# A change to a kernel

A Trainium2 kernel in Tile. Each change is traced through the code before it is run; then its result is given, and at the end why.

## The inputs

From the reference program:

~~~python
kernel_name = 'mk_gnn_resnorm_d2_gnn_r8_4ca959'
~~~

The reference program's inputs, by name, type and shape:

~~~text
x: float32 [1250, 512]
src: int32 [40000]
dst: int32 [40000]
edge_attr_64: float32 [40000, 64]
L0_gnn_ln1_g: float32 [512]
L0_gnn_ln1_b: float32 [512]
L0_gnn_Wl: float32 [512, 512]
L0_gnn_Wr: float32 [512, 512]
L0_gnn_att: float32 [8, 64]
L0_gnn_gat_bias: float32 [512]
L0_gnn_ln2_g: float32 [512]
L0_gnn_ln2_b: float32 [512]
L0_gnn_W1: float32 [512, 2048]
L0_gnn_b1: float32 [2048]
L0_gnn_W2: float32 [2048, 512]
L0_gnn_b2: float32 [512]
L1_gnn_W_e: float32 [64, 512]
L1_gnn_b_e: float32 [512]
L1_gnn_W1: float32 [512, 1024]
L1_gnn_b1: float32 [1024]
L1_gnn_g1: float32 [1024]
L1_gnn_beta1: float32 [1024]
L1_gnn_W2: float32 [1024, 512]
L1_gnn_b2: float32 [512]
L1_gnn_g2: float32 [512]
L1_gnn_beta2: float32 [512]
L1_gnn_eps: float32 []
~~~

## The kernel

This version passes the check below. Parts that the changes do not touch are left out, as marked.

~~~python
from contextlib import ExitStack
import concourse.bass as bass
import concourse.tile as tile
from concourse import mybir
from concourse._compat import with_exitstack
F32 = mybir.dt.float32
BF16 = mybir.dt.bfloat16
I32 = mybir.dt.int32
AF = mybir.ActivationFunctionType
OP = mybir.AluOpType
AX = mybir.AxisListType
PSUM = bass.MemoryType.PSUM
DRAM = bass.MemoryType.DRAM
P = 128
N = 1250
D = 512
HEADS = 8
CH = D // HEADS
E = 40000
ED = 64
FF = 4 * D
KD = D // P
NB = 10
PN = [128] * 9 + [98]
# ... lines 25 to 32 left out
BIG = 1e30
# ... lines 34 to 36 left out
def general_path(ctx, tc, x, src, dst, edge_attr, ln1_g, ln1_b, Wl, Wr, att, gat_bias,
# ... lines 38 to 41 left out
    def after(ins, others, why):
        for o in others:
            tc.add_manual_dep(ins.ins, o.ins.name, sync_dep, reason=why)
# ... lines 45 to 48 left out
        tc.declare_no_dep(s.ins, group=group, reason="rows are unique")
# ... lines 50 to 52 left out
    def gather(rows, table, idx):
        return nc.gpsimd.indirect_dma_start(
            out=rows, out_offset=None, in_=table,
            in_offset=bass.IndirectOffsetOnAxis(ap=idx, axis=0))
    dram = ctx.enter_context(tc.tile_pool(name="dram", bufs=1, space=DRAM))
    xl_t = dram.tile([N, D], F32, name="xl_t")
# ... lines 59 to 62 left out
    xb_t = dram.tile([N, D], F32, name="xb_t")
    agg_t = dram.tile([N, D], F32, name="agg_t")
    aggc_t = dram.tile([NT, D], F32, name="aggc_t")
    const = ctx.enter_context(tc.tile_pool(name="const", bufs=1))
# ... lines 67 to 69 left out
    def row(ap, n, name, pool=const):
        t = pool.tile([P, n], F32, name=name)
        nc.sync.dma_start(t, bass.AP(tensor=ap.tensor, offset=ap.offset, ap=[[0, P], [1, n]]))
        return t
    jp = const.tile([P, P], I32, name="jp")
    nc.gpsimd.iota(jp, pattern=[[1, P]], base=0, channel_multiplier=-1)
    ident = const.tile([P, P], F32, name="ident")
    nc.vector.tensor_scalar(ident, jp, 0.0, None, op0=OP.is_equal)
# ... lines 78 to 80 left out
    nc.vector.tensor_scalar(lower, jp, 0.0, None, op0=OP.is_lt)
    upper = const.tile([P, P], F32, name="upper")
    nc.vector.tensor_scalar(upper, jp, 0.0, None, op0=OP.is_gt)
    shift = const.tile([P, P], F32, name="shift")
    nc.vector.tensor_scalar(shift, jp, 1.0, None, op0=OP.is_equal)
    ones = const.tile([P, 1], F32, name="ones")
    nc.vector.memset(ones, 1.0)
    ln_eps = const.tile([P, 1], F32, name="ln_eps")
# ... lines 89 to 93 left out
    first = const.tile([P, 3], F32, name="first")
# ... lines 95 to 99 left out
    be_b = row(b_e, D, "be_b")
    eps1 = row(eps, 1, "eps1")
    nc.vector.tensor_scalar(eps1, eps1, 1.0, None, op0=OP.add)
    cols = const.tile([P, 52], F32, name="cols")
    with tc.tile_pool(name="colsp", bufs=1) as cp, tc.tile_pool(name="colsq", bufs=1, space=PSUM) as cq:
        rows = cp.tile([52, P], F32, name="rows")
        at = 0
# ... lines 107 to 109 left out
        pt = cq.tile([P, 52], F32, name="pt")
# ... lines 111 to 114 left out
    def row_stats(pool, mv, b, t):
        st = pool.tile([P, 6], F32, name="st", bufs=3)
# ... lines 117 to 119 left out
        nc.scalar.activation(rs, var, AF.Sqrt, bias=ln_eps)
        nc.vector.reciprocal(rs, rs)
    with tc.tile_pool(name="fillp", bufs=1) as fp:
# ... lines 123 to 134 left out
    with ExitStack() as s1:
        wp = s1.enter_context(tc.tile_pool(name="wp", bufs=1))
        np_ = s1.enter_context(tc.tile_pool(name="np", bufs=2))
        nq = s1.enter_context(tc.tile_pool(name="nq", bufs=1, space=PSUM))
        wl = wp.tile([P, KD, D], F32, name="wl")
        nc.sync.dma_start(wl, Wl.rearrange("(k p) d -> p k d", p=P))
        wr = wp.tile([P, KD, D], F32, name="wr")
        nc.sync.dma_start(wr, Wr.rearrange("(k p) d -> p k d", p=P))
# ... lines 143 to 149 stand in the diff
        s_i = sp.tile([EP, ET], I32, name="s_i")
        nc.sync.dma_start(s_i, src.rearrange("(p t) -> p t", p=EP))
        d_f = sp.tile([EP, ET], F32, name="d_f")
        nc.vector.tensor_copy(d_f, d_i)
        hi_i = sp.tile([EP, ET], I32, name="hi_i")
        nc.vector.tensor_scalar(hi_i, d_i, LOB, None, op0=OP.arith_shift_right)
        lo_i = sp.tile([EP, ET], I32, name="lo_i")
# ... lines 157 to 195 left out
                    same = sw.tile([EP, EP], BF16, name="same")
# ... lines 197 to 216 left out
        mv = np_.tile([P, NB, 2], F32, name="mv", bufs=1)
# ... lines 218 to 220 left out
        rs = np_.tile([P, NB], F32, name="rs", bufs=1)
# ... lines 222 to 229 left out
            pt = nq.tile([P, KD, P], F32, name="pt1")
            for k in range(KD):
                nc.tensor.transpose(pt[:, k, :pn], h[:pn, k * P:(k + 1) * P], ident[:pn, :pn])
            hT = np_.tile([P, KD, P], F32, name="hT")
            nc.scalar.copy(hT[:, :, :pn], pt[:, :, :pn])
            for w, table in ((wl, xl_t), (wr, xr_t)):
                pm = nq.tile([P, D], F32, name="pm")
                for k in range(KD):
                    nc.tensor.matmul(pm[:pn], hT[:, k, :pn], w[:, k, :], start=(k == 0), stop=(k == KD - 1))
                o = np_.tile([P, D], F32, name="xo", bufs=3)
# ... lines 240 to 246 left out
    G = 8
# ... lines 248 to 251 left out
        ep = s2.enter_context(tc.tile_pool(name="ep", bufs=2))
# ... lines 253 to 276 left out
            pb = psum.tile([P, 4, P], F32, name="pb")
# ... lines 278 to 290 left out
                xr = ep.tile([P, 4, D], F32, name="xr", bufs=3)
# ... lines 292 to 301 left out
            pd = eq.tile([G * HEADS, P], F32, name="pd", tag="ptr")
# ... lines 303 to 357 left out
    x1 = ffx.tile([P, NB, D], F32, name="x1")
    mv = ffx.tile([P, NB, 2], F32, name="mv3")
# ... lines 360 to 392 left out
        begin = mp.tile([1, NT], F32, name="begin")
# ... lines 394 to 419 left out
            pa = mq.tile([P, D], F32, name="pa")
# ... lines 421 to 437 left out
            den = mw.tile([P, 2, HEADS], F32, name="den")
            nc.vector.tensor_mul(den[:pn, 0, :], w[:pn, 0, :], tb[:pn, D:D + HEADS])
            nc.vector.tensor_mul(den[:pn, 1, :], w[:pn, 1, :], sm[:pn, 0:HEADS])
            rd = mw.tile([P, HEADS], F32, name="rd")
# ... lines 442 to 460 left out
        rs = mp.tile([P, NB], F32, name="rs3")
        inverse_std(rs, mv[:, :, 1])
        mv2 = mp.tile([P, NB, 2], F32, name="mv4")
# ... lines 464 to 480 left out
                pu = hq.tile([P, 512], F32, name="pu", bufs=3)
# ... lines 482 to 488 left out
                py = hq.tile([P, D], F32, name="py")
# ... lines 490 to 503 left out
            xb = mw.tile([P, D], F32, name="xb")
# ... lines 505 to 507 left out
    vp = ctx.enter_context(tc.tile_pool(name="vp", bufs=1))
    v1 = vp.tile([P, KD, 2 * D], F32, name="v1")
    nc.sync.dma_start(v1, V1.rearrange("(k p) f -> p k f", p=P))
    v2 = vp.tile([P, 2 * KD, D], F32, name="v2")
# ... lines 512 to 516 left out
        we = fp.tile([P, D], F32, name="we", bufs=1)
# ... lines 518 to 521 left out
            ea = fp.tile([P, 4, ED], F32, name="ea")
# ... lines 523 to 552 left out
    with ExitStack() as s5:
        lp = s5.enter_context(tc.tile_pool(name="lp", bufs=1))
        lw = s5.enter_context(tc.tile_pool(name="lw", bufs=3))
        lq = s5.enter_context(tc.tile_pool(name="lq", bufs=2, space=PSUM))
# ... lines 557 to 560 left out
        hT = lp.tile([P, KD, N], F32, name="hT5")
# ... lines 562 to 578 left out
        def layer(src_t, nk, w, nf, bias, gain, beta, name):
            z = lp.tile([P, nf, N], F32, name=name)
            mv = lp.tile([P, nf, 2], F32, name=name + "mv")
            for f in range(nf):
                st = lw.tile([P, 3, 6], F32, name="st5")
# ... lines 584 to 602 left out
        mv = lp.tile([P, NB, 2], F32, name="mv6")
        nc.vector.memset(mv, 0.0)
        for b in range(NB):
# ... lines 606 to 609 left out
            xv = x_sb[:pn, b, :]
            nc.vector.tensor_add(xv, xv, pt[:pn])
            row_stats(lw, mv, b, xv)
        rs = lp.tile([P, NB], F32, name="rs6")
        inverse_std(rs, mv[:, :, 1])
        for b in range(NB):
            pn = PN[b]
            o = lw.tile([P, D], F32, name="o6")
# ... lines 618 to 630 stand in the diff
def parts(k, most):
    n = -(-k // most)
    cut = [k * i // n for i in range(n + 1)]
    return [(a, b - a) for a, b in zip(cut, cut[1:])]
@with_exitstack
def gnn_kernel(ctx, tc, x, src, dst, edge_attr, ln1_g, ln1_b, Wl, Wr, att, gat_bias,
               ln2_g, ln2_b, W1, b1, W2, b2, W_e, b_e, V1, c1, g1, beta1, V2, c2, g2, beta2,
# ... lines 638 to 640 left out
    no_sync = mybir.DependencyInfo(mybir.DependencyClass.NoSync, mybir.DependencyReason.DATA)
    def after(ins, others, why):
        for o in others:
            tc.add_manual_dep(ins.ins, o.ins.name, sync_dep, reason=why)
# ... lines 645 to 648 left out
        tc.declare_no_dep(s.ins, group=group, reason="rows are unique")
        tc.add_to_no_dep_group(group, s.ins)
        return s
    def gather(rows, table, idx):
        return nc.gpsimd.indirect_dma_start(
            out=rows, out_offset=None, in_=table,
            in_offset=bass.IndirectOffsetOnAxis(ap=idx, axis=0))
    dram = ctx.enter_context(tc.tile_pool(name="dram", bufs=1, space=DRAM))
    xl_t = dram.tile([N + 1, XW], F32, name="xl_t")
    hn_t = dram.tile([N, D], F32, name="hn_t")
    xx_t = dram.tile([N, 2 * D], F32, name="xx_t")
    tab_t = dram.tile([NP, 4], F32, name="tab_t")
    const = ctx.enter_context(tc.tile_pool(name="const", bufs=1))
    def row(ap, n, name, pool=const):
        t = pool.tile([P, n], F32, name=name)
        nc.sync.dma_start(t, bass.AP(tensor=ap.tensor, offset=ap.offset, ap=[[0, P], [1, n]]))
        return t
    jp = const.tile([P, P], I32, name="jp")
    nc.gpsimd.iota(jp, pattern=[[1, P]], base=0, channel_multiplier=-1)
    ident = const.tile([P, P], F32, name="ident")
    nc.vector.tensor_scalar(ident, jp, 0.0, None, op0=OP.is_equal)
    ones = const.tile([P, P], F32, name="ones")
    nc.vector.memset(ones, 1.0)
    ln_eps = const.tile([P, 1], F32, name="ln_eps")
    nc.vector.memset(ln_eps, LN_EPS)
    def inverse_std(rs, var):
        nc.scalar.activation(rs, var, AF.Sqrt, bias=ln_eps[:rs.shape[0]])
        nc.vector.reciprocal(rs, rs)
    def row_stats(pool, mv, t):
        st = pool.tile([P, 6], F32, name="st", bufs=3)
        n = t.shape[0]
        nc.vector.bn_stats(st[:n], t)
        nc.vector.bn_aggr(mv, st[:n])
    v_i = const.tile([P, NB], I32, name="v_i")
    v_c = const.tile([P, NB], I32, name="v_c")
    w_i = const.tile([P, NB], I32, name="w_i")
# ... lines 685 to 690 stand in the diff
        kq = s0.enter_context(tc.tile_pool(name="kq", bufs=1, space=PSUM))
        d_i = kp.tile([EP, ET], I32, name="d_i")
        nc.sync.dma_start(d_i, dst.rearrange("(p t) -> p t", p=EP))
        d2_i = kp.tile([EP, ET], I32, name="d2_i")
        nc.vector.memset(d2_i, float(1 << 20))
# ... lines 696 to 700 left out
        wl = kp.tile([P, KD, D + HEADS], F32, name="wl")
        nc.sync.dma_start(wl[:, :, 0:D], Wl.rearrange("(k p) d -> p k d", p=P))
        att_b = row(att, D, "att_b", kp)
        rows = kp.tile([68, P], F32, name="rows")
        at = 0
        for v, n in ((b1, 16), (c1, 8), (g1, 8), (beta1, 8), (c2, 4), (g2, 4), (beta2, 4),
# ... lines 707 to 712 stand in the diff
            hp = s1.enter_context(tc.tile_pool(name="hp", bufs=1))
            lo_i = hp.tile([EP, ET], I32, name="lo_i")
            hi_i = hp.tile([EP, ET], I32, name="hi_i")
            nc.vector.tensor_scalar(hi_i, d_i, LOB, None, op0=OP.arith_shift_right)
            nc.vector.tensor_scalar(lo_i, d_i, LO - 1, None, op0=OP.bitwise_and)
# ... lines 718 to 730 left out
            pt = kq.tile([P, 68], F32, name="pt", tag="s")
# ... lines 732 to 745 left out
        lw = s0.enter_context(tc.tile_pool(name="lw", bufs=2))
        lq = s0.enter_context(tc.tile_pool(name="lq", bufs=2, space=PSUM))
# ... lines 748 to 751 left out
        mv = lw.tile([P, NB, 2], F32, name="mv", bufs=1)
# ... lines 753 to 755 left out
        rs = lw.tile([P, NB], F32, name="rs", bufs=1)
# ... lines 757 to 763 left out
        def project():
            hT = kp.tile([P, KD, N], F32, name="hT")
            zero = kp.tile([1, HEADS, CX], F32, name="zero")
            nc.vector.memset(zero, 0.0)
            nc.vector.memset(zero[:, :, CH:], -BIG)
            nc.sync.dma_start(xl_t[N:N + 1, :], zero.rearrange("p h c -> p (h c)"))
            for n0, nn in NCH:
                blocks = range(n0 // P, (n0 + nn + P - 1) // P)
                for k in range(KD):
                    pt = lq.tile([P, 512], F32, name="pt1")
                    for b in blocks:
                        pn = PN[b]
                        nc.tensor.transpose(pt[:, b * P - n0:b * P - n0 + pn], hn[:pn, b, k * P:(k + 1) * P],
                                            ident[:pn, :pn])
                    nc.scalar.activation(hT[:, k, n0:n0 + nn], pt[:, :nn], AF.Identity,
                                         scale=cols[:, 52 + k:53 + k], bias=cols[:, 56 + k:57 + k])
                for b in blocks:
                    pn = PN[b]
                    ns = slice(b * P, b * P + pn)
                    o = lw.tile([P, HEADS, CX], F32, name="xo", bufs=3)
                    pm = lq.tile([P, D], F32, name="pm", bufs=1)
                    ps = lq.tile([P, HEADS], F32, name="ps", bufs=1)
# ... lines 786 to 795 stand in the diff
            for j in range(2):
                nc.tensor.matmul(pl[32 * q:32 * q + 32, j, :], cv[:, j, :], hsel[:, q, :], start=True, stop=True)
        rec = kp.tile([P, NB, 4], F32, name="rec")
        nc.vector.memset(rec, 0.0)
        nc.vector.tensor_copy(rec[:, :, 0:2], pl.rearrange("p j b -> p b j"))
        nid = kp.tile([P, NB], F32, name="nid")
# ... lines 802 to 821 left out
        puts = [scatter(tab_t, rank_i[:, b:b + 1], rec[:, b, :], NP - 1, "tab") for b in range(NB)]
        xx = kp.tile([P, NB, D], F32, name="xx")
        for j, (o, vec) in enumerate(((xx, gatb_b), (x_sb, b2_b))):
            for b0, b1_ in ((0, 3), (3, 6), (6, 9), (9, 10)):
                pn = PN[b0]
                nc.vector.tensor_tensor(o[:pn, b0:b1_, :], x_sb[:pn, b0:b1_, :],
                                        vec[:pn, None, :].to_broadcast([pn, b1_ - b0, D]), op=OP.add)
            cs = slice(j * D, j * D + D)
            nc.sync.dma_start(xx_t[0:1152, cs].rearrange("(b p) d -> p b d", p=P), o[:, 0:9, :])
            nc.sync.dma_start(xx_t[1152:N, cs], o[:PN[9], 9, :])
# ... lines 832 to 837 stand in the diff
        first = kp.tile([P, NB], F32, name="first")
# ... lines 839 to 845 stand in the diff
        s_n = kp.tile([P, KS], I32, name="s_n")
        src_v = src.rearrange("(e o) -> e o", o=1)
        for b in range(NB):
            gather(s_n[:, KO[b]:KO[b] + KB[b]], src_v, w_i[:, b:b + 1])
        kk = kp.tile([P, KS], F32, name="kk")
# ... lines 851 to 854 left out
        for b in range(NB):
            ks = slice(KO[b], KO[b] + KB[b])
            nc.vector.tensor_scalar(kk[:, ks], kk[:, ks], skip[:, b:b + 1], None, op0=OP.subtract)
            nc.vector.tensor_scalar(ok[:, ks], kk[:, ks], 0.0, None, op0=OP.is_ge)
            nc.vector.scalar_tensor_tensor(ok[:, ks], kk[:, ks], so[:, b, 1:2], ok[:, ks], op0=OP.is_lt, op1=OP.mult)
        s_f = kp.tile([P, KS], F32, name="s_f")
# ... lines 861 to 907 stand in the diff
        V, A, T, G = (inorder(e) for e in (nc.vector, nc.scalar, nc.tensor, nc.gpsimd))
        def get(rows, table, idx):
            return G.indirect_dma_start(out=rows, out_offset=None, in_=table,
# ... lines 911 to 918 stand in the diff
        V.memset(none, -NEG)
# ... lines 920 to 931 stand in the diff
        def load_ffn(ins):
            for k in range(KD):
                after(nc.sync.dma_start(w1[:, k, :], W1[k * P:(k + 1) * P, :]), [ins], "behind the first gathers")
# ... lines 935 to 986 stand in the diff
                    A.activation(uT, pu, AF.Gelu, bias=cols[:, f:f + 1])
                    uTs.append(uT)
# ... lines 989 to 1023 stand in the diff
            for j in range(cn):
                at = KO[g["b"]] + g["k0"] + c0 + j
# ... lines 1026 to 1031 stand in the diff
                            zn.rearrange("p n (h c) -> p (n h) c", c=CX), axis=AX.X, op=OP.add)
            g["xg"].append(xg)
        def softmax(g):
            n, S, blk = g["n"], g["S"], g["blk"]
            m_old = blk["m"]
            m = sp.tile([P, HEADS], F32, name="m")
            V.tensor_reduce(m, S[:, :n, :].rearrange("p n h -> p h n"), axis=AX.X, op=OP.max)
            V.tensor_tensor(m, m, m_old, op=OP.max)
            V.tensor_copy(S[:, n, :], m_old)
            blk["m"] = m
            g["w"] = w = sp.tile([P, GN + 1, HEADS], F32, name="w")
# ... lines 1043 to 1078 stand in the diff
                blk["den"] = gd
                blk["acc"] = bp.tile([P, D], F32, name="acc", bufs=2)
                ins = A.copy(blk["acc"], pacc)
                if g["b"] == ORDER[0]:
                    load_ffn(ins)
                return
            acc = blk["acc"]
            den = sp.tile([P, HEADS], F32, name="den")
            V.tensor_mul(den, blk["den"], r)
            V.tensor_add(den, den, gd)
            blk["den"] = den
            if not g["last"]:
                V.tensor_mul(heads(acc), heads(acc), r[:, :, None].to_broadcast([P, HEADS, CH]))
                V.tensor_add(acc, acc, pacc)
                return
            rd = sp.tile([P, 2, HEADS], F32, name="rd")
            V.tensor_scalar(rd[:, 0, :], den, 1e-16, None, op0=OP.add)
# ... lines 1096 to 1160 stand in the diff
        lw = s2.enter_context(tc.tile_pool(name="lw2", bufs=2))
        lq = s2.enter_context(tc.tile_pool(name="lq2", bufs=1, space=PSUM))
        def dense(pz, src_t, nk, w, f, i):
            n0, nn = NCH[i]
            for k in range(nk):
                nc.tensor.matmul(pz[:, :nn], w[:, k, f * P:(f + 1) * P], src_t[:, k, n0:n0 + nn],
                                 start=(k == 0), stop=(k == nk - 1))
        def first_dense(i):
            n0, nn = NCH[i]
            for f in range(2 * KD):
                pz = lq.tile([P, 512], F32, name="pz")
                dense(pz, hT, KD, v1, f, i)
                nc.scalar.activation(z1[:, f, n0:n0 + nn], pz[:, :nn], AF.Identity, bias=cols[:, 16 + f:17 + f])
                nc.vector.bn_stats(st1[:, f, i, :], z1[:, f, n0:n0 + nn])
# ... lines 1175 to 1194 stand in the diff
                    wd = min(2, cn - j) * ED
                    nc.tensor.transpose(pt[:wd, j // 2, :], ea[:, (c0 + j) * ED:(c0 + j) * ED + wd], ident)
                full = cn // 2
                if full:
                    nc.scalar.copy(eaT[:, :full, :], pt[:, :full, :])
                if cn % 2:
                    nc.scalar.copy(eaT[:ED, full, :], pt[:ED, full, :])
                return eaT
            def edges(b, at0, cn, eaT, pd):
                for d0 in range(0, cn, 4):
                    dn = min(4, cn - d0)
                    xs = xp_.tile([P, 4, D], F32, name="xs")
                    for j in range(dn):
                        at = at0 + d0 + j
                        gather(xs[:, j, :], xb_t, src_i[:, at:at + 1])
                    for j in range(0, dn, 2):
# ... lines 1211 to 1216 left out
                        xv = xs[:, j:j + m, :]
# ... lines 1218 to 1220 left out
            def finish(b, pd):
                h = ep.tile([P, D], F32, name="h5", bufs=1)
                nc.vector.scalar_tensor_tensor(h, x_out[:, b, :], eps1, pd[:, 0, :], op0=OP.mult, op1=OP.add)
                nc.vector.tensor_add(h, h, pd[:, 1, :])
                pn = PN[b]
                pt = hq.tile([P, KD, P], F32, name="pt6", tag="pt5")
# ... lines 1227 to 1248 stand in the diff
                        at += 1
            for _ in work:
                pass
        lp = s2.enter_context(tc.tile_pool(name="lp", bufs=1))
        tq = s2.enter_context(tc.tile_pool(name="tq", bufs=5, space=PSUM))
        def batch_norm(st, f0, f1, g0, nf):
# ... lines 1255 to 1269 left out
        st2 = lp.tile([P, KD, 3, 6], F32, name="st2")
# ... lines 1271 to 1303 left out
        mv = lp.tile([P, NB, 2], F32, name="mv6")
# ... lines 1305 to 1307 left out
        rs = lp.tile([P, NB], F32, name="rs6")
# ... lines 1309 to 1348 left out
~~~

## The check

Each version is built for the chip and then run in the instruction-level simulator with its race detector on. The run must end, and the outputs must be finite and agree with the reference within bounds. A version can fail by a data race, a semaphore race, a deadlock, NaN or inf, wrong values, a read of memory that it has not written, or a refusal by the build. The simulator fills memory that was never written with NaN and refuses most reads of bytes that still belong to an earlier tile. Tile gives a tile its slot at its first write; tiles of one tag take their slots in the order in which the code first writes them, while other ready work may be reordered; a deadlock over slots is found when the kernel is built.

## Change 1, to the kernel above

~~~diff
--- before.py
+++ after.py
@@ -143,7 +143,7 @@
         ln1g_b = row(ln1_g, D, "ln1g_b", wp)
         ln1b_b = row(ln1_b, D, "ln1b_b", wp)
         sp = s1.enter_context(tc.tile_pool(name="sp", bufs=1))
-        sw = s1.enter_context(tc.tile_pool(name="sw", bufs=2))
+        sw = s1.enter_context(tc.tile_pool(name="sw", bufs=1))
         sq = s1.enter_context(tc.tile_pool(name="sq", bufs=2, space=PSUM))
         d_i = sp.tile([EP, ET], I32, name="d_i")
         nc.sync.dma_start(d_i, dst.rearrange("(p t) -> p t", p=EP))
@@ -618,13 +618,15 @@
             nc.vector.tensor_scalar(o[:pn], x_sb[:pn, b, :], mv[:pn, b, 0:1], rs[:pn, b:b + 1],
                                     op0=OP.subtract, op1=OP.mult)
             nc.sync.dma_start(out[b * P:b * P + pn, :], o[:pn])
-KB = [56, 40, 37, 35, 33, 32, 31, 29, 27, 25]
+KB = [44, 40, 37, 35, 33, 32, 31, 29, 27, 25]
 KO = [sum(KB[:b]) for b in range(NB)]
 KS = sum(KB)
 NP = NB * P
+V0 = PN[NB - 1]
+VN = P - V0
 CX = CH + 1
 XW = HEADS * CX
-CN, GB = 5, 6
+CN, GB = 5, 7
 GN = 20
 ORDER = range(NB - 1, -1, -1)
 NEG = 1e38
@@ -685,6 +687,7 @@
     src_i = const.tile([P, KS], I32, name="src_i")
     flag = const.tile([1, 1], I32, name="flag")
     cols = const.tile([P, 68], F32, name="cols")
+    wr = const.tile([P, KD, D], F32, name="wr")
     ncols = const.tile([P, 2 * KD], F32, name="ncols")
     with ExitStack() as s0:
         kp = s0.enter_context(tc.tile_pool(name="kp", bufs=1))
@@ -707,6 +710,7 @@
                      (ln1_g, 4), (ln1_b, 4), (ln2_g, 4), (ln2_b, 4)):
             nc.sync.dma_start(rows[at:at + n, :], v.rearrange("(k p) -> k p", p=P))
             at += n
+        nc.sync.dma_start(wr, Wr.rearrange("(k p) d -> p k d", p=P))
         gatb_b = row(gat_bias, D, "gatb_b", kp)
         b2_b = row(b2, D, "b2_b", kp)
         with ExitStack() as s1:
@@ -786,10 +790,11 @@
                     for k in range(KD):
                         nc.tensor.matmul(pm[:pn], hT[:, k, ns], wl[:, k, 0:D], start=(k == 0), stop=(k == KD - 1))
                     for k in range(KD):
-                        nc.tensor.matmul(ps[:pn], hT[:, k, ns], wl[:, k, D:], start=(k == 0), stop=(k == KD - 1))
+                        ins = nc.tensor.matmul(ps[:pn], hT[:, k, ns], wl[:, k, D:], start=(k == 0), stop=(k == KD - 1))
                     nc.scalar.copy(o[:pn, :, 0:CH], pm[:pn].rearrange("p (h c) -> p h c", c=CH))
                     nc.scalar.copy(o[:pn, :, CH], ps[:pn])
-                    nc.sync.dma_start(xl_t[ns, :], o[:pn].rearrange("p h c -> p (h c)"))
+                    nc.scalar.dma_start(xl_t[ns, :], o[:pn].rearrange("p h c -> p (h c)"))
+            return ins
         pl = kq.tile([P, 2, NB], F32, name="pl", tag="s")
         hsel = ident[0:HI, 0:HI].rearrange("p (b q) -> p q b", q=4)
         for q in range(4):
@@ -832,6 +837,30 @@
         so = kp.tile([P, NB, 4], F32, name="so")
         ld = nc.sync.dma_start(so, tab_t.rearrange("(b p) w -> p b w", p=P))
         after(ld, puts, "all nodes are placed")
+        sv = kp.tile([P, 4], F32, name="sv")
+        nc.vector.memset(sv, 0.0)
+        ld = nc.sync.dma_start(sv[V0:P, :], tab_t[0:VN, :])
+        after(ld, puts, "all nodes are placed")
+        free = kp.tile([P, 1], F32, name="free")
+        nc.vector.tensor_scalar(free, jp[:, 0:1], float(-V0), None, op0=OP.is_le)
+        held = kp.tile([P, 1], F32, name="held")
+        nc.vector.tensor_scalar(held, free, -1.0, 1.0, op0=OP.mult, op1=OP.add)
+        past = kp.tile([P, 1], F32, name="past")
+        nc.vector.tensor_scalar(past, free, float(KB[0]), None, op0=OP.mult)
+        most = kp.tile([P, NB], F32, name="most")
+        for b in range(NB):
+            nc.vector.memset(most[:, b:b + 1], float(KB[b]))
+        nc.vector.tensor_scalar(most[:, 0:1], jp[:, 0:1], float(-VN), float(KB[NB - 1]), op0=OP.is_gt, op1=OP.mult)
+        nc.vector.tensor_scalar(most[:, 0:1], most[:, 0:1], float(KB[0]), None, op0=OP.add)
+        sl = so[:, NB - 1, :]
+        full = kp.tile([P, NB], F32, name="full")
+        nc.vector.tensor_tensor(full, so[:, :, 1], most, op=OP.is_gt)
+        nc.vector.tensor_copy(v_i, so[:, :, 2])
+        nc.vector.scalar_tensor_tensor(sl[:, 0:1], sl[:, 0:1], held, past, op0=OP.mult, op1=OP.add)
+        nc.vector.tensor_add(sl[:, 0:1], sl[:, 0:1], sv[:, 0:1])
+        nc.vector.tensor_sub(past, sv[:, 1:2], past)
+        nc.vector.scalar_tensor_tensor(sl[:, 1:2], past, 0.0, sl[:, 1:2], op0=OP.max, op1=OP.add)
+        nc.vector.scalar_tensor_tensor(sl[:, 2:3], sl[:, 2:3], held, sv[:, 2:3], op0=OP.mult, op1=OP.add)
         kb = kp.tile([P, NB], F32, name="kb")
         for b in range(NB):
             nc.vector.memset(kb[:, b:b + 1], float(KB[b]))
@@ -839,7 +868,6 @@
         nc.vector.tensor_scalar(first, kb, -1.0, float(E), op0=OP.mult, op1=OP.add)
         nc.vector.tensor_tensor(first, first, so[:, :, 0], op=OP.min)
         nc.vector.tensor_copy(w_i, first)
-        nc.vector.tensor_copy(v_i, so[:, :, 2])
         nc.vector.tensor_scalar(v_c, so[:, :, 2], float(N - 1), None, op0=OP.min)
         skip = kp.tile([P, NB], F32, name="skip")
         nc.vector.tensor_sub(skip, so[:, :, 0], first)
@@ -861,47 +889,52 @@
         nc.vector.tensor_scalar(s_f, s_n, float(-N), None, op0=OP.add)
         nc.vector.tensor_mul(s_f, s_f, ok)
         nc.vector.tensor_scalar(src_i, s_f, float(N), None, op0=OP.add)
+        end = project()
         bad = kp.tile([P, 2], F32, name="bad")
         nc.vector.memset(bad, 0.0)
         d_f = kp.tile([EP, ET], F32, name="d_f")
         nc.vector.tensor_tensor(d_f, d_i, d2_i, op=OP.is_gt)
         nc.vector.tensor_reduce(bad[:EP, 0:1], d_f, axis=AX.X, op=OP.add)
-        nc.vector.tensor_tensor(kb, so[:, :, 1], kb, op=OP.is_gt)
-        nc.vector.tensor_reduce(bad[:, 1:2], kb, axis=AX.X, op=OP.add)
+        nc.vector.tensor_reduce(bad[:, 1:2], full, axis=AX.X, op=OP.add)
         pb = kq.tile([1, 2], F32, name="pb", tag="s")
-        nc.tensor.matmul(pb, ones[:, 0:1], bad, start=True, stop=True)
+        ins = nc.tensor.matmul(pb, ones[:, 0:1], bad, start=True, stop=True)
+        tc.add_manual_dep(ins.ins, end.ins.name, no_sync, reason="PE is not held up for the flag")
         bad1 = kp.tile([1, 1], F32, name="bad1")
         nc.vector.tensor_reduce(bad1, pb, axis=AX.X, op=OP.max)
         nc.vector.tensor_scalar(flag, bad1, 1.0, None, op0=OP.min)
-        project()
     def short_path():
         with ExitStack() as sa:
             fast = sa.enter_context(tc.tile_pool(name="fast", bufs=1))
             fdram = sa.enter_context(tc.tile_pool(name="fdram", bufs=1, space=DRAM))
             xb_t = fdram.tile([N + 1, D], F32, name="xb_t")
-            x_out = fast.tile([P, NB, D], F32, name="x_out")
-            be_b = row(b_e, D, "be_b", fast)
+            xo_t = fdram.tile([NP, D], F32, name="xo_t")
             eps1 = row(eps, 1, "eps1", fast)
             nc.vector.tensor_scalar(eps1, eps1, 1.0, None, op0=OP.add)
+            back = fast.tile([P, P], F32, name="back")
+            nc.vector.tensor_scalar(back, jp, float(-V0), None, op0=OP.is_equal)
+            lone = fast.tile([P, 1], F32, name="lone")
+            nc.vector.tensor_scalar(lone, jp[:, 0:1], float(-VN), -0.1 * BIG, op0=OP.is_le, op1=OP.mult)
+            s2 = sa.enter_context(ExitStack())
+            early = {}
             with ExitStack() as s1:
-                attention(s1, xb_t, x_out, be_b)
-            with ExitStack() as s2:
-                second(s2, xb_t, x_out, eps1)
-    def attention(s1, xb_t, x_out, be_b):
+                attention(s1, xb_t, xo_t, back, lone, lambda: begin(s2, early))
+            second(s2, early, xb_t, xo_t, eps1, back)
+    def attention(s1, xb_t, xo_t, back, lone, follow):
+        sg = s1.enter_context(ExitStack())
+        gp = sg.enter_context(tc.tile_pool(name="gp", bufs=GB, side="right"))
         ap = s1.enter_context(tc.tile_pool(name="ap", bufs=1))
-        gp = s1.enter_context(tc.tile_pool(name="gp", bufs=GB))
         sp = s1.enter_context(tc.tile_pool(name="sp", bufs=3))
         bp = s1.enter_context(tc.tile_pool(name="bp", bufs=1))
         aq = s1.enter_context(tc.tile_pool(name="aq", bufs=1, space=PSUM))
-        last = {}
+        latest = {}
         def inorder(engine):
             class Kept:
                 def __getattr__(self, name):
                     def call(*args, **kw):
                         ins = getattr(engine, name)(*args, **kw)
-                        if engine in last:
-                            tc.add_manual_dep(ins.ins, last[engine].ins.name, no_sync, reason="order of the program")
-                        last[engine] = ins
+                        if engine in latest:
+                            tc.add_manual_dep(ins.ins, latest[engine].ins.name, no_sync, reason="order of the program")
+                        latest[engine] = ins
                         return ins
                     return call
             return Kept()
@@ -911,8 +944,6 @@
                                         in_offset=bass.IndirectOffsetOnAxis(ap=idx, axis=0))
         def heads(t):
             return t.rearrange("p (h c) -> p h c", c=CH)
-        wr = ap.tile([P, KD, D], F32, name="wr")
-        nc.sync.dma_start(wr, Wr.rearrange("(k p) d -> p k d", p=P))
         att_b = bp.tile([P, D], F32, name="att_b", tag="t")
         nc.sync.dma_start(att_b, bass.AP(tensor=att.tensor, offset=att.offset, ap=[[0, P], [1, D]]))
         none = ap.tile([1, D], F32, name="none")
@@ -920,12 +951,10 @@
         nc.sync.dma_start(xb_t[N:N + 1, :], none)
         low = ap.tile([P, HEADS], F32, name="low")
         V.memset(low, -0.1 * BIG)
+        be_b = row(b_e, D, "be_b", ap)
         w1 = ap.tile([P, KD, FF], F32, name="w1")
         w2 = ap.tile([P, FF // P, D], F32, name="w2")
-        nxr = aq.tile([P, 2, 512], F32, name="nxr").rearrange("p a b -> p (a b)")[:, 0:XW]
         patt = aq.tile([P, 2, 512], F32, name="patt").rearrange("p a b -> p (a b)")[:, 0:XW]
-        nxr3 = nxr.rearrange("p (h c) -> p h c", c=CX)
-        V.memset(nxr3[:, :, CH:], -NEG)
         patt3 = patt.rearrange("p (h c) -> p h c", c=CX)
         V.memset(patt3[:, :, CH:], 1.0)
         A.mul(patt3[:, :, 0:CH], heads(att_b), 0.8)
@@ -935,52 +964,58 @@
             for f in range(0, FF // P, 4):
                 after(nc.sync.dma_start(w2[:, f:f + 4, :], W2[f * P:(f + 4) * P, :].rearrange("(f p) d -> p f d", p=P)),
                       [ins], "behind the first gathers")
-        def rows_of(b):
-            xn = bp.tile([P, D], F32, name="xn")
-            get(xn, hn_t, v_c[:, b:b + 1])
-            xx = bp.tile([P, 2 * D], F32, name="xx", bufs=3)
-            get(xx, xx_t, v_c[:, b:b + 1])
-            return dict(b=b, xn=xn, xx=xx)
+        def normed_of(b):
+            blk = dict(b=b, xn=bp.tile([P, D], F32, name="xn"))
+            get(blk["xn"], hn_t, v_c[:, b:b + 1])
+            return blk
+        def rows_of(blk):
+            blk["xx"] = bp.tile([P, 2 * D], F32, name="xx", bufs=3)
+            get(blk["xx"], xx_t, v_c[:, blk["b"]:blk["b"] + 1])
         def xr_of(blk):
-            pt = aq.tile([P, KD, P], F32, name="pt1", tag="pu", bufs=2)
+            pt = aq.tile([P, KD, P], F32, name="pt1", tag="pu", bufs=3)
             for k in range(KD):
                 T.transpose(pt[:, k, :], blk["xn"][:, k * P:(k + 1) * P], ident)
-            xT = bp.tile([P, KD, P], F32, name="xT")
+            xT = bp.tile([P, KD, P], F32, name="xT", tag="t")
             for k in range(KD):
                 A.activation(xT[:, k, :], pt[:, k, :], AF.Identity,
                              scale=ncols[:, k:k + 1], bias=ncols[:, KD + k:KD + k + 1])
-            pm = aq.tile([P, D], F32, name="pm", tag="pu", bufs=2)
+            pm = aq.tile([P, D], F32, name="pm", tag="pu", bufs=3)
             for k in range(KD):
                 T.matmul(pm, xT[:, k, :], wr[:, k, :], start=(k == 0), stop=(k == KD - 1))
-            blk["xr"] = bp.tile([P, D], F32, name="xr")
-            A.copy(blk["xr"], pm)
+            blk["nxr"] = nxr = bp.tile([P, HEADS, CX], F32, name="nxr", bufs=2)
+            A.copy(nxr[:, :, 0:CH], heads(pm))
+            V.memset(nxr[:, :, CH:], -NEG)
+        late, done, going, tails, held = [], [], [], [], []
+        def norm(t, o):
+            mv = sp.tile([P, 2], F32, name="mv2")
+            st = sp.tile([P, 6], F32, name="st2")
+            V.bn_stats(st, t)
+            V.bn_aggr(mv, st)
+            rs = sp.tile([P, 2], F32, name="rs")
+            A.activation(rs[:, 0:1], mv[:, 1:2], AF.Sqrt, bias=ln_eps)
+            yield True
+            V.reciprocal(rs[:, 0:1], rs[:, 0:1])
+            V.scalar_tensor_tensor(rs[:, 1:2], mv[:, 0:1], -1.0, rs[:, 0:1], op0=OP.mult, op1=OP.mult)
+            A.activation(o, t, AF.Identity, scale=rs[:, 0:1], bias=rs[:, 1:2])
         def ffn(blk):
-            b, x1 = blk["b"], blk["acc"]
-            def norm(t, o):
-                mv = sp.tile([P, 2], F32, name="mv2")
-                st = sp.tile([P, 6], F32, name="st2")
-                V.bn_stats(st, t)
-                V.bn_aggr(mv, st)
-                rs = sp.tile([P, 1], F32, name="rs")
-                A.activation(rs, mv[:, 1:2], AF.Sqrt, bias=ln_eps)
-                yield True
-                V.reciprocal(rs, rs)
-                V.tensor_scalar(o, t, mv[:, 0:1], rs, op0=OP.subtract, op1=OP.mult)
             h = bp.tile([P, D], F32, name="h", bufs=2)
-            yield from norm(x1, h)
-            pt = aq.tile([P, KD, P], F32, name="pt2", tag="pu", bufs=2)
+            yield from norm(blk["acc"], h)
+            y = blk["xx"][:, D:]
+            V.tensor_add(y, y, blk["acc"])
+            held.pop(0)
+            pt = aq.tile([P, KD, P], F32, name="pt2", tag="pu", bufs=3)
             for k in range(KD):
                 T.transpose(pt[:, k, :], h[:, k * P:(k + 1) * P], ident)
             hT = bp.tile([P, KD, P], F32, name="hT")
             for k in range(KD):
                 A.activation(hT[:, k, :], pt[:, k, :], AF.Identity,
                              scale=cols[:, 60 + k:61 + k], bias=cols[:, 64 + k:65 + k])
-            py = aq.tile([P, D], F32, name="py")
+            py = aq.tile([P, D], F32, name="py", bufs=2)
             nf = FF // P
             uTs = []
             for f in range(nf + 2):
                 if f < nf:
-                    pu = aq.tile([P, P], F32, name="pu", tag="pu", bufs=2)
+                    pu = aq.tile([P, P], F32, name="pu", tag="pu", bufs=3)
                     for k in range(KD):
                         T.matmul(pu, w1[:, k, f * P:(f + 1) * P], hT[:, k, :], start=(k == 0), stop=(k == KD - 1))
                     uT = bp.tile([P, P], F32, name="uT", bufs=4)
@@ -989,35 +1024,47 @@
                 if f >= 2:
                     T.matmul(py, uTs[f - 2], w2[:, f - 2, :], start=(f == 2), stop=(f == nf + 1))
                 yield False
-            y = blk["xx"][:, D:]
-            V.tensor_add(y, y, x1)
-            held.pop(0)
+            tails.append(end_of(blk["b"], y, py))
+        def end_of(b, y, py):
+            for _ in range(2):
+                yield True
+            V.tensor_add(y, y, py)
+            xo = bp.tile([P, D], F32, name="xo")
+            yield from norm(y, xo)
+            nc.sync.dma_start(xo_t[b * P:(b + 1) * P, :], xo)
             yield True
-            V.tensor_add(y, y, py)
-            yield from norm(y, x_out[:, b, :])
             xb = bp.tile([P, D], F32, name="xb", tag="h", bufs=2)
-            V.tensor_add(xb, x_out[:, b, :], be_b)
-            late.append((b, xb))
-        def flush():
-            while late:
-                b, xb = late.pop(0)
-                s = G.indirect_dma_start(
-                    out=xb_t, out_offset=bass.IndirectOffsetOnAxis(ap=v_i[:, b:b + 1], axis=0),
-                    in_=xb, in_offset=None, bounds_check=N - 1, oob_is_err=False)
-                tc.declare_no_dep(s.ins, group="xb", reason="rows are unique")
-                tc.add_to_no_dep_group("xb", s.ins)
-        late, done, going, held = [], [], [], []
+            V.tensor_add(xb, xo, be_b)
+            yield True
+            s = G.indirect_dma_start(
+                out=xb_t, out_offset=bass.IndirectOffsetOnAxis(ap=v_i[:, b:b + 1], axis=0),
+                in_=xb, in_offset=None, bounds_check=N - 1, oob_is_err=False)
+            tc.declare_no_dep(s.ins, group="xb", reason="rows are unique")
+            tc.add_to_no_dep_group("xb", s.ins)
         def advance(parts_):
             for _ in range(parts_):
                 if not going and done:
                     going.append(ffn(done.pop(0)))
                 if not going:
                     return
-                try:
-                    if next(going[0]):
-                        return
-                except StopIteration:
+                if next(going[0], None) is None:
                     going.pop()
+                elif not going:
+                    return
+        def point(parts_):
+            for t in list(tails):
+                if next(t, None) is None:
+                    tails.remove(t)
+            for _ in range(parts_):
+                if not going and done:
+                    going.append(ffn(done.pop(0)))
+                if not going:
+                    return
+                got = next(going[0], None)
+                if got is None:
+                    going.pop()
+                elif got:
+                    return
         def scores(g, c):
             c0, cn = g["cuts"][c]
             xg = gp.tile([P, CN, XW], F32, name="xg")
@@ -1026,6 +1073,7 @@
                 get(xg[:, j, :], xl_t, src_i[:, at:at + 1])
             z = ap.tile([P, CN, XW], F32, name="z")
             zn = z[:, :cn, :]
+            nxr = g["blk"]["nxr"].rearrange("p h c -> p (h c)")
             V.tensor_tensor(zn, xg[:, :cn, :], nxr[:, None, :].to_broadcast([P, cn, XW]), op=OP.max)
             V.tensor_tensor(zn, zn, patt[:, None, :].to_broadcast([P, cn, XW]), op=OP.mult)
             V.tensor_reduce(g["S"][:, c0:c0 + cn, :].rearrange("p n h -> p (n h)"),
@@ -1043,36 +1091,37 @@
             V.tensor_tensor(S[:, :n + 1, :], S[:, :n + 1, :], m[:, None, :].to_broadcast([P, n + 1, HEADS]),
                             op=OP.subtract)
             A.activation(w[:, :n + 1, :], S[:, :n + 1, :], AF.Exp)
-        def by_act(g, j):
+        def row_of(g, j):
             c = [i for i, (c0, cn) in enumerate(g["cuts"]) if c0 <= j < c0 + cn][0]
-            xg = g["xg"][c]
-            for h in range(HEADS):
-                xv = xg[:, j - g["cuts"][c][0], h * CX:h * CX + CH]
-                A.activation(xv, xv, AF.Copy, scale=g["w"][:, j, h:h + 1])
-        def add_up(g, j, c):
-            xv = g["xg"][c][:, j - g["cuts"][c][0], :].rearrange("p (h c) -> p h c", c=CX)[:, :, 0:CH]
-            T.matmul(g["pacc"].rearrange("p (h c) -> p h c", c=CH), ident, xv, start=(j == 0), stop=(j == g["n"] - 1))
+            return g["xg"][c][:, j - g["cuts"][c][0], :].rearrange("p (h c) -> p h c", c=CX)[:, :, 0:CH]
+        def add_up(g, j):
+            T.matmul(heads(g["pacc"]), ident, row_of(g, j), start=(j == 0), stop=(j == g["n"] - 1))
         def weigh(g):
-            w, n = g["w"], g["n"]
+            w, n, na = g["w"], g["n"], g["act"]
             g["gd"] = gd = sp.tile([P, HEADS], F32, name="gd")
             V.tensor_reduce(gd, w[:, :n, :].rearrange("p n h -> p h n"), axis=AX.X, op=OP.add)
             g["pacc"] = aq.tile([P, D], F32, name="pacc")
-            mine = n - g["act"]
             for c, (c0, cn) in enumerate(g["cuts"]):
-                k = min(cn, mine - c0)
+                a = max(c0, na)
+                k = c0 + cn - a
                 if k > 0:
-                    xv = g["xg"][c][:, :k, :].rearrange("p n (h c) -> p n h c", c=CX)[:, :, :, 0:CH]
-                    V.tensor_mul(xv, xv, w[:, c0:c0 + k, :, None].to_broadcast([P, k, HEADS, CH]))
-                for j in range(c0, c0 + cn):
-                    if j >= mine:
-                        if j >= mine + 2:
-                            by_act(g, j)
-                        if (j - mine) % 2:
-                            advance(1)
-                    add_up(g, j, c)
+                    xv = g["xg"][c][:, a - c0:cn, :].rearrange("p n (h c) -> p n h c", c=CX)[:, :, :, 0:CH]
+                    V.tensor_mul(xv, xv, w[:, a:a + k, :, None].to_broadcast([P, k, HEADS, CH]))
+            for j in range(na):
+                xv = row_of(g, j)
+                for h in range(HEADS):
+                    A.activation(xv[:, h, :], xv[:, h, :], AF.Copy, scale=w[:, j, h:h + 1])
+                if j % 2:
+                    advance(1)
+                    add_up(g, j - 1)
+                    add_up(g, j)
+                elif j == na - 1:
+                    add_up(g, j)
+            for j in range(na, n):
+                add_up(g, j)
         def merge(g):
             blk, r, gd, pacc = g["blk"], g["w"][:, g["n"], :], g["gd"], g["pacc"]
-            if g["first"]:
+            if "acc" not in blk:
                 while len(held) > 1:
                     advance(1)
                 held.append(blk)
@@ -1096,65 +1145,103 @@
             V.reciprocal(rd[:, 0, :], rd[:, 0, :])
             V.tensor_mul(rd[:, 1, :], rd[:, 0, :], r)
             t = bp.tile([P, D], F32, name="t")
-            V.tensor_mul(heads(acc), heads(acc), rd[:, 1, :, None].to_broadcast([P, HEADS, CH]))
-            V.tensor_mul(heads(t), heads(pacc), rd[:, 0, :, None].to_broadcast([P, HEADS, CH]))
-            V.tensor_add(acc, acc, blk["xx"][:, 0:D])
-            V.tensor_add(acc, acc, t)
+            if g["b"] == NB - 1:
+                V.tensor_mul(heads(acc), heads(acc), r[:, :, None].to_broadcast([P, HEADS, CH]))
+                V.tensor_add(acc, acc, pacc)
+                pa = aq.tile([P, D], F32, name="pa", tag="pu", bufs=3)
+                T.matmul(pa, back, acc, start=True, stop=True)
+                pd = aq.tile([P, 2, HEADS], F32, name="pd", tag="pu", bufs=3)
+                T.matmul(pd[:, 0, :], back, den, start=True, stop=True)
+                T.matmul(pd[:, 1, :], back, blk["m"], start=True, stop=True)
+                over["acc"] = ap.tile([P, D], F32, name="oacc")
+                A.copy(over["acc"], pa)
+                over["den"] = ap.tile([P, HEADS], F32, name="oden")
+                A.copy(over["den"], pd[:, 0, :])
+                over["m"] = ap.tile([P, HEADS], F32, name="om")
+                A.activation(over["m"], pd[:, 1, :], AF.Identity, bias=lone)
+                V.tensor_mul(heads(t), heads(acc), rd[:, 0, :, None].to_broadcast([P, HEADS, CH]))
+                V.tensor_add(acc, t, blk["xx"][:, 0:D])
+            else:
+                V.tensor_mul(heads(acc), heads(acc), rd[:, 1, :, None].to_broadcast([P, HEADS, CH]))
+                V.tensor_mul(heads(t), heads(pacc), rd[:, 0, :, None].to_broadcast([P, HEADS, CH]))
+                V.tensor_add(acc, acc, blk["xx"][:, 0:D])
+                V.tensor_add(acc, acc, t)
             done.append(blk)
+        over = {}
         groups = []
         for b in ORDER:
             cuts = parts(KB[b], GN)
             for k0, n in cuts:
                 groups.append(dict(b=b, k0=k0, n=n, first=(k0 == 0), last=(k0 + n == KB[b]), cuts=parts(n, CN),
-                                   act=n * 3 // 10, xg=[]))
-        blk = rows_of(ORDER[0])
+                                   act=n // 2, xg=[]))
+        groups[0]["cuts"] = [(0, 2)] + [(2 + a, k) for a, k in parts(groups[0]["n"] - 2, CN)]
+        groups[-1]["act"] = groups[-1]["n"] // 4
+        blk = normed_of(ORDER[0])
         xr_of(blk)
-        A.copy(nxr3[:, :, 0:CH], heads(blk["xr"]))
         weighing = merging = ahead = None
         for i, g in enumerate(groups):
             if g["first"]:
                 if i:
                     blk = ahead
                 blk["m"] = low
+                if g["b"] == 0:
+                    while len(held) > 1:
+                        advance(1)
+                    held.append(blk)
+                    blk.update(over)
             g["blk"] = blk
             g["S"] = sp.tile([P, GN + 1, HEADS], F32, name="S")
             for c in range(len(g["cuts"])):
                 scores(g, c)
                 if c == 0:
-                    if g["last"] and i + 1 < len(groups):
-                        ahead = rows_of(groups[i + 1]["b"])
-                    advance(3)
                     if merging:
                         merge(merging)
                     if weighing:
                         weigh(weighing)
                     merging = weighing
-                    flush()
+                    if g["last"]:
+                        rows_of(blk)
+                    if g["last"] and i + 1 < len(groups):
+                        ahead = normed_of(groups[i + 1]["b"])
                 if c == 1 and ahead and g["last"]:
                     xr_of(ahead)
-                advance(3)
-            if g["last"] and ahead:
-                A.copy(nxr3[:, :, 0:CH], heads(ahead["xr"]))
+                point(3)
             softmax(g)
-            for j in range(g["n"] - g["act"], g["n"])[:2]:
-                by_act(g, j)
             weighing = g
         merge(merging)
         weigh(weighing)
+        sg.close()
+        follow()
         merge(weighing)
-        while going or done:
-            advance(1)
-        flush()
-    def second(s2, xb_t, x_out, eps1):
-        vp = s2.enter_context(tc.tile_pool(name="vp", bufs=1))
-        v1 = vp.tile([P, KD, 2 * D], F32, name="v1")
-        nc.sync.dma_start(v1, V1.rearrange("(k p) f -> p k f", p=P))
-        v2 = vp.tile([P, 2 * KD, D], F32, name="v2")
-        nc.sync.dma_start(v2, V2.rearrange("(k p) d -> p k d", p=P))
-        we = vp.tile([P, 2, D], F32, name="we")
-        nc.vector.memset(we, 0.0)
+        while going or done or tails:
+            point(1)
+    def begin(s2, early):
+        er = s2.enter_context(tc.tile_pool(name="er", bufs=1, side="right"))
+        early["ep"] = ep = s2.enter_context(tc.tile_pool(name="ep", bufs=2, side="right"))
+        early["we"] = we = er.tile([P, 2, D], F32, name="we")
+        nc.gpsimd.memset(we, 0.0)
         nc.sync.dma_start(we[0:ED, 0, :], W_e)
         nc.sync.dma_start(we[ED:P, 1, :], W_e)
+        early["features"] = [features_of(ep, *u) for u in spans[:2]]
+        early["v1"] = v1 = er.tile([P, KD, 2 * D], F32, name="v1")
+        nc.sync.dma_start(v1, V1.rearrange("(k p) f -> p k f", p=P))
+        early["v2"] = v2 = er.tile([P, 2 * KD, D], F32, name="v2")
+        nc.sync.dma_start(v2, V2.rearrange("(k p) d -> p k d", p=P))
+    spans = [(b, e0, en) for b in (NB - 1, *range(NB - 1)) for e0, en in parts(KB[b], 28)]
+    def features_of(ep, b, e0, en):
+        wx = w_i[:, b:b + 1]
+        if e0:
+            wx = ep.tile([P, 1], I32, name="wx")
+            nc.vector.tensor_scalar(wx, w_i[:, b:b + 1], float(e0), None, op0=OP.add)
+        ea = ep.tile([P, 28 * ED], F32, name="ea", bufs=3)
+        gather(ea[:, :en * ED], edge_attr, wx)
+        return ea
+    def second(s2, early, xb_t, xo_t, eps1, back):
+        vp = s2.enter_context(tc.tile_pool(name="vp", bufs=1))
+        v1, v2, we, ep = (early[k] for k in ("v1", "v2", "we", "ep"))
+        x_out = vp.tile([P, NB, D], F32, name="x_out")
+        for b in (NB - 1, *range(NB - 1)):
+            nc.sync.dma_start(x_out[:, b, :], xo_t[b * P:(b + 1) * P, :])
         hT = vp.tile([P, KD, N], F32, name="hT5")
         z1 = vp.tile([P, 2 * KD, N], F32, name="z1")
         st1 = vp.tile([P, 2 * KD, 3, 6], F32, name="st1")
@@ -1175,20 +1262,16 @@
                 yield
         with ExitStack() as s3:
             xp_ = s3.enter_context(tc.tile_pool(name="xsp", bufs=5))
-            ep = s3.enter_context(tc.tile_pool(name="ep", bufs=2))
             eq = s3.enter_context(tc.tile_pool(name="eq", bufs=2, space=PSUM))
             hq = s3.enter_context(tc.tile_pool(name="hq", bufs=1, space=PSUM))
-            pend = {}
+            pend = {u: ea for u, ea in zip(spans, early["features"])}
             def turn(b, e0, en, c0, cn):
+                at = spans.index((b, e0, en))
                 if c0 == 0:
-                    wx = w_i[:, b:b + 1]
-                    if e0:
-                        wx = ep.tile([P, 1], I32, name="wx")
-                        nc.vector.tensor_scalar(wx, w_i[:, b:b + 1], float(e0), None, op0=OP.add)
-                    ea = ep.tile([P, 28 * ED], F32, name="ea", bufs=3)
-                    gather(ea[:, :en * ED], edge_attr, wx)
-                    pend["ea"] = ea
-                ea = pend["ea"]
+                    for u in spans[at:at + 2]:
+                        if u not in pend:
+                            pend[u] = features_of(ep, *u)
+                ea = pend[b, e0, en]
                 pt = hq.tile([P, KD, P], F32, name="pt5")
                 eaT = ep.tile([P, KD, P], F32, name="eaT")
                 for j in range(0, cn, 2):
@@ -1227,22 +1310,29 @@
                 for k in range(KD):
                     nc.tensor.transpose(pt[:, k, :], h[:, k * P:(k + 1) * P], ident)
                 nc.scalar.copy(hT[:, :, b * P:b * P + pn], pt[:, :, :pn])
-            units = [(b, e0, en, c0, min(8, en - c0)) for b in range(NB) for e0, en in parts(KB[b], 28)
-                     for c0 in range(0, en, 8)]
+            units = [(b, e0, en, c0, min(8, en - c0)) for b, e0, en in spans for c0 in range(0, en, 8)]
             work, at = None, 0
             eaT = turn(*units[0])
             for n, (b, e0, en, c0, cn) in enumerate(units):
                 if e0 == 0 and c0 == 0:
                     pd = hq.tile([P, 2, D], F32, name="pd")
-                    nc.vector.memset(pd, 0.0)
+                    if b == 0:
+                        nc.tensor.matmul(pd[:, 0, :], back, h9, start=True, stop=True)
+                        nc.vector.memset(pd[:, 1, :], 0.0)
+                    else:
+                        nc.vector.memset(pd, 0.0)
                 ahead = turn(*units[n + 1]) if n + 1 < len(units) else None
                 for _ in edges(b, KO[b] + e0 + c0, cn, eaT, pd):
                     if work is not None and next(work, 0) == 0:
                         work = None
                 eaT = ahead
                 if e0 + c0 + cn == KB[b]:
+                    if b == NB - 1:
+                        h9 = ep.tile([P, D], F32, name="h9", bufs=1)
+                        nc.vector.tensor_copy(h9, pd[:, 0, :])
+                        nc.vector.tensor_add(h9, h9, pd[:, 1, :])
                     finish(b, pd)
-                    if b in (3, 7, 9):
+                    if b in (3, 7, 8):
                         for _ in work or ():
                             pass
                         work = first_dense(at)
~~~

### Trace

1. Hunks in order.
   - General path: pool `sw` goes from 2 buffers to 1.
   - Constants: `KB[0]` 56→44 (KS 345→333), `V0`=98, `VN`=30, `GB` 6→7.
   - `wr` moves to `const` and loads in the setup.
   - `project()` returns its last matmul, stores through the scalar queue and runs earlier.
   - New arithmetic on `so` (`sv`, `free`, `held`, `past`, `most`, `full`).
   - `short_path`: `xo_t` in DRAM, `back`, `lone`, right-side pools.
   - Attention: `nxr` moves from PSUM to SBUF, `pu` 3 buffers, `py` 2, new `tails`, new ACT split, block 9 hands its state to block 0.
   - `begin`/`second`: early loads, order 9,0..8, `h9`.

2. Overflow indices. `jp[p,j]=j-p`, so `jp[:,0]=-p`. `free` is 1 for p≥98. `most[:,0]` is 44+25=69 for p<30 and 44 elsewhere. For p=98, `sl[:,0:1]` becomes 0·old+44+start(rank 0); the count becomes max(deg-44,0) plus the old count of an empty rank; the id becomes rank 0's id. For p=5, `held`=1 and `sv`=0, so nothing changes. `sv` is zeroed whole before `sv[V0:P, :]` is loaded, and that load carries `after(ld, puts, ...)`. `full` is taken before `sl` is modified, and `v_i` is also copied before it, so block 9's scatter keeps the original ids while `v_c` gets the real node. A degree too large still raises `flag`. The arithmetic closes.

3. Moving the state. `back[p,j]=1` where p=j+98, and a matmul gives lhsT.T @ rhs, so row j of `pa` is `acc[j+98]`, and zero for j≥30. `lone` is -1e29 for p≥30, else 0. Block 0 then starts with acc 0, den 0, m -1e29 there, the same as `low`. An overflow partition with no edges sees scores near -1e30 against m=-1e29, so exp gives 0; den+1e-16 keeps the reciprocal finite. The two `pd` matmuls share a bank, each with `start=True`; the Trainium skill's PSUM page says that clears bits, not data, and nothing accumulates after, so both halves stand. `blk["m"]` is m of group 1, read at trip 3 before softmax(3); with 3 buffers its slot is reused only by softmax(4).

4. Is `over` full before `blk.update(over)`? Block 9 has groups 0 and 1; merge(1) runs in trip 3; block 0 starts at trip 18. `"acc" not in blk` is then false for block 0, so merge(18) rescales `oacc` by r and adds. Softmax(18) used `over["m"]` as `m_old`, since the update follows `blk["m"] = low`. Consistent.

5. PSUM in `aq`: `patt` 2 banks, `pu` 3, `py` 2, `pacc` 1 = 8. `pa`, `pd` and `pm` use the `pu` tag. Exactly full.

6. SBUF during attention, bytes per partition. `ap`: none 2048, low 32, be_b 2048, w1 32768, w2 32768, z 10400, over tiles 2112 = 82176. `gp`: 7×10400=72800. `sp`: about 4800. `bp`: t 2048, xn 2048, xx 12288, nxr 4160, h 4096, hT 2048, uT 2048, xo 2048, acc 4096 = 34880. `const` about 11650, fast 576. Total about 206880 against about 208 KiB. It fits with about 6 KB over. `begin` takes 36864 in `er` and roughly 30 KB in `ep`, after `sg.close()` freed 72800. In `second`, the visible pools sum to about 200 KB; tiles of `lw2` are left out, so that total stays incomplete.

7. Could a slot wait be circular? `xg`: scores(i,0) holds at most 4+1 slots of 7; weigh(i-1) is emitted before scores(i,1). `xx`, 3 buffers: `rows_of` for the block in position k+3 comes at trip 2k+7. ffn(k) enters `done` at trip 2k+3 and needs 20 calls; each trip gives at least 3 from weigh and about 9 or more from at least three `point(3)`, so it ends in trip 2k+4. The last read of `xx` is the tail's fourth call, one per point, hence by trip 2k+6. It is emitted before the gather that needs the slot.

8. `held`: at trip 18 block 0 is appended before merge(16), which may then see two entries. The older, position 7, entered `done` at trip 17, so `advance(1)` reaches `held.pop(0)`. The loop ends. `held` only counts, so the changed order of entries is harmless. `acc` has 2 buffers, and block 0 uses `oacc`, outside them.

9. Tails: `py` is read at a tail's third call, long before the second next block's `py`. `xo` has 1 buffer; the older tail goes first in the list and is about six points ahead. `xb` shares tag `h`: written at call five and scattered at call six; at most one `h` is first written between, and it takes the other slot. `t` shared with `xT` and `att_b`: every reader is emitted before the next writer on in-order V, A and T. No cycle.

10. `weigh`: VectorE scales rows from max(c0,na) on, ScalarE rows 0..na-1. For na=6 the adds run 0,1 / 2,3 / 4,5, then 6..n-1; for na=3 row 2 is caught by `j == na - 1`. Every row is added once; start at 0, stop at n-1. `nxr` is filled in two parts (`A.copy`, `V.memset`), and `xr_of` on the last group merely recomputes block 0's own from `xn`.

11. Setup order: `pb` waits on `end` by a no-sync PE order; `project()` does not read `bad` or `flag`. `wr` is written in setup and read in attention under that same name.

12. `second`: `x_out` is loaded from `xo_t`, all 1280 rows of which the ten tails write. `spans` gives (9,0,25),(0,0,22),(0,22,22)...; the two early `ea` match the first two keys, and 3 buffers cover the current and next span since `ea` is consumed inside `turn`. `h9` is written at the end of block 9, before block 0's `pd` matmul reads it. That matmul covers all of bank `pd[:,0,:]` with `start=True`; the later adds are VectorE's, which read `pd` and write it back. `pd[:,1,:]` is zeroed, the seed the PSUM page calls safe. `h9`'s add has one PSUM input. `first_dense` after b=8 has 8 and 9 ready.

13. `sw` with one buffer: most of the loop that uses it is left out, so whether two tiles of one tag overlap there cannot be settled.

14. Weighing: no printed line yields a fault. The riskiest new access is block 0 starting from block 9's shifted state; `blk.update(over)` at trip 18, with merge(1) at trip 3, closes it. What remains is the unseen `sw` loop and the unseen parts of the space totals. The forecast is that the version passes.

Verdict before the run: it passes the check (chance of passing: 77 in 100).

### Result

The version passed the check. It also gave the right result on a Trainium2 chip.

## Why change 1 passed

A near version deadlocked:

~~~text
DeadlockException: Deadlock detected!
Tile xx_2090 (needed by I-2093, InstDMACopy from kernel.py::934) is waiting for a slot of tag 'xx' (without tag= or offset=, a tile's tag is its name) of pool 'bp' (bufs=3); all of that tag's slots are held by xx_1128, xx_1266, xx_1617.
If the tiles on a line above must be live at the same time, raise bufs= for their tag or give some of them another tag.
  line 1436, in kernel: with _tile.TileContext(nc) as tc:
~~~

From that version to this one:

~~~diff
--- before.py
+++ after.py
@@ -1200,9 +1200,8 @@
                         weigh(weighing)
                     merging = weighing
-                    if i == 0:
+                    if g["last"]:
                         rows_of(blk)
                     if g["last"] and i + 1 < len(groups):
                         ahead = normed_of(groups[i + 1]["b"])
-                        rows_of(ahead)
                 if c == 1 and ahead and g["last"]:
                     xr_of(ahead)
~~~

The easiest place to break was tag `xx` of pool `bp`, with `bufs=3`. The gather into it is issued through the in-order wrapper `G`, and the slot is freed only after the block's tail has run `norm(y, xo)`, because `y` is `blk["xx"][:, D:]`.

The protecting line is `rows_of(blk)` under `if g["last"]`: a block asks for its slot in its own last group. Block position 3 then asks in trip 7. Position 0 enters `done` in trip 3, its `ffn` ends in trip 4, and its fourth tail call, the last read of `y`, comes at the last `point(3)` of trip 5.

The near version called `rows_of(ahead)` one block earlier, so position 3 asked in trip 5 at `c == 0`, before that trip's points. Its message shows this: `xx_2090` waits while `xx_1128`, `xx_1266` and `xx_1617` hold all three slots. The four are likely positions 3, 0, 1 and 2; the message prints no positions. Likely, later `xl_t` gathers queue behind the waiting gather, and VectorE work before the releasing tail needs them. The rule comes from the message, that all slots of the tag are held, and from the code's program order.

The trace in hindsight. The forecast was right. Step 7 decided it: it placed the gather for position k+3 in trip 2k+7, after the last read of `xx`. Its "hence by trip 2k+6" is a safe bound; for position 0 the count gives trip 5. Block 0 has three groups (14, 15, 15), so its gather comes in trip 20, later still.



Step 8's "may then see two entries" is only a hedge: position 7 has popped `held` in trip 17, so the loop does not run there. Step 13 (`sw` with one buffer) and the open totals of step 6 rested on left-out lines. The pass settles that both build, and that the outputs are right on the drawn inputs. The degrees of those inputs are not printed, so how much of the hand-over of steps 2 to 4 they use stays open. The chip run agrees.

To carry over. When a change moves a gather into a Tile tag, count the trips where the earlier tiles of that tag have their last access, and check on the in-order engines that enough of these are emitted before the new first write that fewer than `bufs` tiles still hold slots.
